# A change to a kernel

A Trainium2 kernel in raw Bass. Each change is traced through the code before it is run; then its result is given, and at the end why.

## The inputs

From the reference program:

~~~python
kernel_name = 'mk_adj_ffn_d1_adj_r2_12a894'
_drawn_inputs = setup_inputs
def setup_inputs(seed: int=0):
    np.random.seed(seed)
    _w = jnp.asarray
    def _rec_inputs():
        import jax
        import jax.numpy as jnp
        _gk = jax.random.key(seed)
        x = -0.0005207 + 1.001 * jax.random.normal(jax.random.fold_in(_gk, 1), (4096, 128), jnp.float32)
        _a = jax.random.bernoulli(jax.random.fold_in(_gk, 2), 0.00195312, (4096, 4096))
        _af = _a.astype(jnp.float32)
        adj = _af
        return (x, adj)
    x, adj = _rec_inputs()
    def _L0_gnn_setup():
        import jax, jax.numpy as jnp
        import numpy as np
        N, M, D = (4096, 4096, 128)
        GAMMA = 0.1
        NEG = -9000000000000000.0
        XAVIER_GAIN = 1.414
        key = jax.random.key(seed)
        k1, k2, k3, k4, k5 = jax.random.split(key, 5)
        input1 = jax.random.normal(k1, (N, D), dtype=jnp.float32)
        input2 = jax.random.normal(k2, (M, D), dtype=jnp.float32)
        adj = (jax.random.uniform(k3, (N, M)) < 0.004).astype(jnp.float32)
        std = XAVIER_GAIN * float(np.sqrt(2.0 / (D + 1)))
        a1 = jax.random.normal(k4, (D, 1), dtype=jnp.float32) * std
        a2 = jax.random.normal(k5, (D, 1), dtype=jnp.float32) * std
        return {'input1': input1, 'input2': input2, 'adj': adj, 'a1': a1, 'a2': a2}
    _L0_gnn_all = _L0_gnn_setup()
    _L0_gnn_in = {k: v for k, v in _L0_gnn_all.items() if k in ('input2', 'a1', 'a2')}
    del _L0_gnn_all
    def _L0_ffn_setup():
        import jax, jax.numpy as jnp
        import numpy as np
        IN_CH = 128
        OUT_CH = 128
        key = jax.random.key(seed)
        kx, kw, kb = jax.random.split(key, 3)
        x = jax.random.normal(kx, (8, 2048, IN_CH), dtype=jnp.float32)
        bound = 1.0 / np.sqrt(IN_CH)
        weight = jax.random.uniform(kw, (OUT_CH, IN_CH), dtype=jnp.float32, minval=-bound, maxval=bound)
        bias = jax.random.uniform(kb, (OUT_CH,), dtype=jnp.float32, minval=-bound, maxval=bound)
        return {'x': x, 'weight': weight, 'bias': bias}
    _L0_ffn_all = _L0_ffn_setup()
    _L0_ffn_in = {k: v for k, v in _L0_ffn_all.items() if k in ('weight', 'bias')}
    del _L0_ffn_all
    return {'x': x, 'adj': adj, 'L0_gnn_input2': _L0_gnn_in['input2'], 'L0_gnn_a1': _L0_gnn_in['a1'], 'L0_gnn_a2': _L0_gnn_in['a2'], 'L0_ffn_weight': _L0_ffn_in['weight'], 'L0_ffn_bias': _L0_ffn_in['bias']}
def setup_inputs(seed=0):
    import zlib
    import numpy as np
    out = dict(_drawn_inputs(seed))
    spreads = {}
    factors = {'L0_ffn_bias': 3.466}
    for name, (base, spread) in spreads.items():
        noise = np.random.default_rng([zlib.crc32(name.encode()), seed]).standard_normal(out[name].shape)
        drawn = base * np.exp(spread * noise) if base else spread * noise
        out[name] = jnp.asarray(drawn.astype(out[name].dtype))
    for name, factor in factors.items():
        out[name] = (out[name] * factor).astype(out[name].dtype)
    return out
~~~

## The kernel

This version passes the check below. Parts that the changes do not touch are left out, as marked.

~~~python
from contextlib import ExitStack
from math import log
import concourse.bass as bass
from concourse import mybir
ALU = mybir.AluOpType
ACT = mybir.ActivationFunctionType
AX = mybir.AxisListType
F32 = mybir.dt.float32
F16 = mybir.dt.float16
I32 = mybir.dt.int32
BF16 = mybir.dt.bfloat16
P = 128
N, M, D = 4096, 4096, 128
TILES = 2
CHUNK = TILES * P
CHUNKS = N // CHUNK
JT = M // P
QUARTERS = 4
QJ = JT // QUARTERS
BUFS = 4
WC = D + 1
EPS = 1e-5
SLOPE = 0.2
GAMMA = 0.1
WSCALE = 4096.0
LOSCALE = 2048.0
STEEP = -1e30
TINY = 1e-30
EPI = 7
PRE = 7
S2_RANGE = 17.0
RANGE_AT = CHUNKS - 2
IN2_LIMIT = 65000.0
IN2_FLOOR = 16.0
NEG = 9e15
GEN = 31
def gnn_ffn(nc, x, adj, in2, a1, a2, w_t, bias, s1_rows, out):
    with ExitStack() as ctx:
        def sb(name, shape, dt):
            return ctx.enter_context(nc.sbuf_tensor(name, shape, dt))
        def ps(name, shape, dt):
            return ctx.enter_context(nc.psum_tensor(name, shape, dt))
        def sem(name):
            return ctx.enter_context(nc.semaphore(name))
        adj_all = sb("adj_all", [P, BUFS, JT, CHUNK], BF16)
        adj_b = [adj_all[:, b, :, :] for b in range(BUFS)]
        stage = adj_all[:, 2:4, :, :].rearrange("p f a b -> p (f a b)").bitcast(F32).rearrange(
            "p (q r) -> p q r", q=QUARTERS)
        plus = [sb(f"plus{b}", [P, JT, CHUNK], BF16) for b in range(2)]
        minus = [sb(f"minus{b}", [P, JT, CHUNK], BF16) for b in range(2)]
        steep = sb("steep", [P, 2, QJ, CHUNK], BF16)
        weights = [sb(f"weights_{k}", [P, JT * 2 * WC], F16) for k in "yuv"]
        w_y, w_u, w_v = [w[:, :].rearrange("p (t a b) -> p t a b", a=2, b=WC) for w in weights]
# ... lines 54 to 60 left out
        xn = late[:, 0, :].rearrange("p (t d) -> p t d", d=D)
        xn_t = late[:, 1, :]
        x1_bias = late[:, 2, :].rearrange("p (t d) -> p t d", d=D)
        o_buf = [late[:, 3 + b, :] for b in range(2)]
# ... lines 65 to 67 left out
        bias_bc = sb("bias_bc", [P, D], F32)
        wt_sb = sb("wt_sb", [P, D], F32)
        ident = sb("ident", [P, P], F32)
        ones = sb("ones", [P, P], F32)
        neg_half = sb("neg_half", [P, TILES], F32)
# ... lines 73 to 89 left out
        pre_s1 = [sb(f"pre_s1_{b}", [P, TILES], F32) for b in range(2)]
# ... lines 91 to 93 left out
        s1_bc = [sb(f"s1_bc{b}", [P, CHUNK], F32) for b in range(2)]
# ... lines 95 to 100 left out
        x1 = [sb(f"x1_{b}", [P, TILES, D], F32) for b in range(2)]
        post_st = sb("post_st", [P, TILES, 6], F32)
        post_mv = sb("post_mv", [P, TILES, 2], F32)
        post_var = sb("post_var", [P, TILES], F32)
        post_rstd = sb("post_rstd", [P, TILES], F32)
# ... lines 106 to 108 left out
        acc_y = [ps(f"acc_y{t}", [P, 512], F32) for t in range(TILES)]
        acc_u = [ps(f"acc_u{t}", [P, 512], F32) for t in range(TILES)]
        acc_v = [ps(f"acc_v{t}", [P, 512], F32) for t in range(TILES)]
        turned = ps("turned", [P, 512], F32)
        small = ps("small", [P, 512], F32)
        xnt_ps = turned[:, 0:CHUNK]
        ffn_ps = small[:, 0:CHUNK]
        spread_ps = small[:, CHUNK:2 * CHUNK]
        outside_ps = small[0:1, CHUNK:CHUNK + 1]
        def as_f32(buf):
            return buf[:, :, :].rearrange("p a b -> p (a b)").bitcast(F32).rearrange(
                "p (q r) -> p q r", q=2)
# ... lines 121 to 135 left out
        xpre_landed = [sem(f"xpre_landed{b}") for b in range(2)]
        xres_landed = [sem(f"xres_landed{b}") for b in range(2)]
        out_stored = [sem(f"out_stored{b}") for b in range(2)]
        s1_stored = [sem(f"s1_stored{b}") for b in range(2)]
        s1_spread = sem("s1_spread")
        s1_ready = sem("s1_ready")
        consts_ready = sem("consts_ready")
        ident_zeroed = sem("ident_zeroed")
        waits_apart = sem("waits_apart")
        range_step = sem("range_step")
        range_ops = sem("range_ops")
        outside_summed = sem("outside_summed")
        outside_ready = sem("outside_ready")
# ... lines 149 to 174 left out
        pre_pool = sem("pre_pool")
        pre_scaled = sem("pre_scaled")
        ac_ready = sem("ac_ready")
        steep_done = sem("steep_done")
        plus_ready = sem("plus_ready")
        minus_ready = sem("minus_ready")
        u_done = sem("u_done")
        tile_done = sem("tile_done")
        num_ready = sem("num_ready")
        epi_step = sem("epi_step")
# ... lines 185 to 187 left out
        tile_left = sem("tile_left")
        post_stats = sem("post_stats")
        post_moments = sem("post_moments")
        post_pool = sem("post_pool")
        xn_ready = sem("xn_ready")
        xn_turned = sem("xn_turned")
        xnt_ready = sem("xnt_ready")
        ffn_done = sem("ffn_done")
        x1b_ready = sem("x1b_ready")
        out_ready = sem("out_ready")
        def cols(tile):
            return slice(tile * P, (tile + 1) * P)
        def run_slots(slot):
            for c in range(CHUNKS):
                slot(c, c % BUFS)
        def landed(n, b):
            return 16 * (n // 2 + 1)
        def adj_in(n, f):
            return 16 * (n // BUFS + 1)
        def inner(c):
            return c >= 1
        def ahead(c, k):
            return c + k < CHUNKS
        def wait_apart(eng, signal, value):
            eng.wait_ge(signal, value)
            eng.sem_inc(waits_apart)
        def range_left(eng):
            eng.wait_ge(outside_ready, 1)
            return eng.value_load(outside[0:1, 0:1], min_val=0, max_val=P)
        block = ctx.enter_context(nc.Block())
        @block.sync
        def _(sp):
            def store_s1(n, b):
                sp.wait_ge(s1_ready, n + 1)
                sp.dma_start(s1_rows[n:n + 1, :], s1_bc[b][0:1, :]).then_inc(s1_stored[b], 16)
            sp.dma_start(a2_bc, a2.partition_broadcast(P)).then_inc(a2_landed, 16)
            sp.dma_start(in2_f[:, 0:QJ, :], in2[:, 0]).then_inc(in2_landed[0], 16)
            sp.dma_start(a1_bc[:, :], a1.partition_broadcast(P)).then_inc(a1_landed, 16)
            sp.dma_start(x_pre[0][:, :, :], x[0]).then_inc(xpre_landed[0], 16)
            for q in range(1, QUARTERS):
                sp.dma_start(in2_f[:, q * QJ:(q + 1) * QJ, :], in2[:, q]).then_inc(in2_landed[q], 16)
            sp.dma_start(x_pre[1][:, :, :], x[1]).then_inc(xpre_landed[1], 16)
            for b in range(2):
                sp.dma_start(x_res[b][:, :, :], x[b]).then_inc(xres_landed[b], 16)
            sp.dma_start(wt_sb[:, :], w_t).then_inc(ffn_w_landed, 16)
            sp.dma_start(bias_bc[:, :], bias.partition_broadcast(P)).then_inc(ffn_w_landed, 16)
            sp.wait_ge(pre_scaled, 1)
            sp.dma_start(x_pre[0][:, :, :], x[2]).then_inc(xpre_landed[0], 16)
            store_s1(0, 0)
            store_s1(1, 1)
            for c in range(CHUNKS):
                b = c % 2
                if c + 3 < CHUNKS:
                    sp.wait_ge(pre_scaled, c + 2)
                    sp.dma_start(x_pre[1 - b][:, :, :], x[c + 3]).then_inc(xpre_landed[1 - b], 16)
                if c + 2 < CHUNKS:
                    sp.wait_ge(y_left, 2 * c + 2)
                    sp.dma_start(x_res[b][:, :, :], x[c + 2]).then_inc(xres_landed[b], 16)
                if c >= 2:
                    sp.wait_ge(out_ready, c - 1)
                    sp.dma_start(out[c - 2], o_buf[b]).then_inc(out_stored[b], 16)
                if c + 2 < CHUNKS:
                    store_s1(c + 2, b)
            sp.wait_ge(out_ready, CHUNKS - 1)
            sp.dma_start(out[CHUNKS - 2], o_buf[CHUNKS % 2]).then_inc(out_stored[CHUNKS % 2], 16)
            last = (CHUNKS - 1) % 2
            sp.wait_ge(out_ready, CHUNKS)
            sp.dma_start(out[CHUNKS - 1], o_buf[last]).then_inc(out_stored[last], 16)
            count = range_left(sp)
            for b in range(2):
                sp.wait_ge(out_stored[b], 16 * CHUNKS // 2)
            for b in range(2):
                sp.wait_ge(s1_stored[b], 16 * CHUNKS // 2)
            with sp.If(count != 0):
                sp.dma_start(gen_in2[:, :, 0:D], in2.rearrange("p q j d -> p (q j) d")).then_inc(gen_weights, 16)
                with sp.Fori(0, CHUNKS) as n:
                    for q in range(QUARTERS):
                        sp.dma_start(stage[:, q, :], adj[n, q]).then_inc(gen_loaded, 16)
                    sp.dma_start(s1_bc[0][:, :], s1_rows[n].partition_broadcast(P)).then_inc(gen_loaded, 16)
                    sp.dma_start(x_res[0][:, :, :], x[n]).then_inc(gen_loaded, 16)
                    sp.wait_ge(gen_step, GEN * n + GEN)
                    sp.dma_start(out[n], o_buf[0]).then_inc(gen_stored, 16)
                    wait_apart(sp, gen_stored, 16 * n + 16)
        @block.gpsimd
        def _(pool):
            nc.gpsimd.memset(ident[:, :], 0.0).then_inc(ident_zeroed, 1)
            nc.gpsimd.memset(ones[:, :], 1.0)
            nc.gpsimd.memset(neg_half[:, :], -0.5)
            pool.wait_ge(ident_zeroed, 1)
            nc.gpsimd.affine_select(out=ident[:, :], in_=ident[:, :], compare_op=ALU.not_equal, fill=1.0,
                                    base=0, pattern=[[-1, P]], channel_multiplier=1).then_inc(consts_ready, 1)
            def load_adj(n):
                for q in range(QUARTERS):
                    nc.gpsimd.dma_start(
                        adj_b[n % BUFS][:, q * QJ:(q + 1) * QJ, :].rearrange("p a b -> p (a b)"),
                        adj[n, q]).then_inc(adj_landed[n % BUFS][q], 16)
            def row_sums(n, b):
                wait_apart(pool, pre_moments, TILES * (n + 1))
                nc.gpsimd.tensor_scalar(pre_var[:, :], pre_mv[:, :, 1], EPS, None,
                                        ALU.add).then_inc(pre_pool, 1)
                pool.wait_ge(pre_pool, PRE * n + 1)
                nc.gpsimd.tensor_tensor(pre_rstd[b][:, :], pre_var[:, :], neg_half[:, :],
                                        ALU.pow).then_inc(pre_pool, 1)
                pool.wait_ge(pre_pool, PRE * n + 2)
                pool.wait_ge(pre_scaled, n + 1)
                if n >= 2:
                    pool.wait_ge(ac_ready, n - 1)
                    pool.wait_ge(s1_spread, n - 1)
                nc.gpsimd.tensor_tensor(pre_s1[b][:, :], pre_dot[b][:, :], pre_rstd[b][:, :],
                                        ALU.mult).then_inc(pre_pool, 1)
            def factors(n, b, first):
                wait_apart(pool, pre_pool, PRE * n + 3)
                if first:
                    pool.wait_ge(g_ready, 1)
                nc.gpsimd.tensor_scalar(pre_h[:, :], pre_s1[b][:, :], g_col[:, 0:1], None,
                                        ALU.add).then_inc(pre_pool, 1)
                wait_apart(pool, pre_pool, PRE * n + 4)
                nc.gpsimd.tensor_scalar(ac_arg[b][:, 0, :], pre_h[:, :], 1.0 - SLOPE, 0.0,
                                        ALU.mult, ALU.min).then_inc(pre_pool, 1)
                nc.gpsimd.tensor_scalar(ac_arg[b][:, 2, :], pre_h[:, :], SLOPE - 1.0, 0.0,
                                        ALU.mult, ALU.min).then_inc(pre_pool, 1)
                wait_apart(pool, pre_pool, PRE * n + 6)
                nc.gpsimd.tensor_scalar(ac_arg[b][:, 1, :], ac_arg[b][:, 0, :], -log(LOSCALE), None,
                                        ALU.add).then_inc(pre_pool, 1)
            def post(n, b):
                wait_apart(pool, post_moments, TILES * (n + 1))
                nc.gpsimd.tensor_scalar(post_var[:, :], post_mv[:, :, 1], EPS, None,
                                        ALU.add).then_inc(post_pool, 1)
                pool.wait_ge(post_pool, 2 * n + 1)
                nc.gpsimd.tensor_tensor(post_rstd[:, :], post_var[:, :], neg_half[:, :],
                                        ALU.pow).then_inc(post_pool, 1)
                if not inner(n):
                    pool.wait_ge(ffn_w_landed, 32)
                else:
                    pool.wait_ge(out_ready, n)
                for t in range(TILES):
                    last_add = nc.gpsimd.tensor_tensor(x1_bias[:, t, :], x1[b][:, t, :], bias_bc[:, :], ALU.add)
                last_add.then_inc(x1b_ready, 1)
# ... lines 326 to 352 left out
            for c in range(CHUNKS):
# ... lines 354 to 358 left out
                if c + BUFS < CHUNKS:
                    pool.wait_ge(y_done, 2 * c + 2)
                    pool.wait_ge(minus_ready, 4 * c + 4)
                    load_adj(c + BUFS)
                if c + 2 < CHUNKS:
                    factors(c + 2, b, False)
            post(CHUNKS - 1, (CHUNKS - 1) % 2)
            with pool.If(range_left(pool) != 0):
                with pool.Fori(0, CHUNKS) as n:
                    wait_apart(pool, gen_step, GEN * n + 23)
                    nc.gpsimd.tensor_scalar(post_var[:, :], post_mv[:, :, 1], EPS, None,
                                            ALU.add).then_inc(gen_step, 1)
                    pool.wait_ge(gen_step, GEN * n + 24)
                    nc.gpsimd.tensor_tensor(post_rstd[:, :], post_var[:, :], neg_half[:, :],
                                            ALU.pow).then_inc(gen_step, 1)
        @block.scalar
        def _(act):
            def sign_tests(n, q, b):
                h = q % 2
                if q >= 2 or n >= 1:
                    act.wait_ge(plus_ready, 4 * n + q - 1)
                for k in range(QJ):
                    jt = q * QJ + k
                    ins = nc.scalar.activation(steep[:, h, k, :], s1_bc[b][:, :], ACT.Relu,
                                               bias=steep_s2[:, jt:jt + 1], scale=STEEP)
                ins.then_inc(steep_done, 1)
            def exps(n, b):
                act.wait_ge(pre_pool, PRE * (n + 1))
                if n >= 2:
                    act.wait_ge(tile_left, 2 * n - 2)
                nc.scalar.activation(ac[b][:, :, :], ac_arg[b][:, :, :], ACT.Exp).then_inc(ac_ready, 1)
            def numerator(n, t, b):
                act.wait_ge(u_done, 2 * n + t + 1)
                act.wait_ge(ac_ready, n + 1)
                nc.scalar.activation(num[t][:, :], acc_u[t][:, 0:WC], ACT.Copy,
                                     scale=ac[b][:, 0, t:t + 1]).then_inc(num_ready, 1)
            def copy_spread(n, b):
                act.wait_ge(s1_spread, n + 1)
                if n >= 2:
                    act.wait_ge(steep_done, 4 * n - 4)
                    act.wait_ge(plus_ready, 4 * n - 4)
                    act.wait_ge(s1_stored[b], landed(n, b) - 16)
                nc.scalar.activation(s1_bc[b][:, :], spread_ps, ACT.Copy).then_inc(s1_ready, 1)
            def copy_turned(n):
                act.wait_ge(xn_turned, n + 1)
                if inner(n):
                    act.wait_ge(ffn_done, n)
                nc.scalar.activation(xn_t, xnt_ps, ACT.Copy).then_inc(xnt_ready, 1)
# ... lines 407 to 410 left out
            def high_u(q):
                act.wait_ge(u_val, q + 1)
                nc.scalar.activation(w_u[:, q * QJ:(q + 1) * QJ, 0, 0:D], val_u[q % 2], ACT.Copy,
                                     scale=1.0 / LOSCALE).then_inc(u_high, 1)
            def high_v(q):
                act.wait_ge(v_val, q + 1)
                nc.scalar.activation(w_v[:, q * QJ:(q + 1) * QJ, 0, 0:D], val_v[q % 2], ACT.Copy,
                                     scale=WSCALE).then_inc(v_high, 1)
            def value_v(q):
                if q >= 2:
                    act.wait_ge(v_low, q - 1)
                for k in range(QJ):
                    jt = q * QJ + k
                    ins = nc.scalar.activation(val_v[q % 2][:, k, :], in2_f[:, jt, :], ACT.Copy,
                                               scale=bd[:, 1, jt:jt + 1])
                ins.then_inc(v_val, 1)
# ... lines 427 to 429 left out
            sign_tests(0, 0, 0)
            act.wait_ge(bd_arg_ready, 2)
            nc.scalar.activation(bd[:, :, :], bd_arg[:, :, :], ACT.Exp).then_inc(bd_ready, 1)
            act.wait_ge(bd_ready, 1)
            for q in range(QUARTERS):
                value_v(q)
# ... lines 436 to 440 left out
                    copy_spread(1, 1)
            exps(0, 0)
            def slot(c, f):
                b = f % 2
                def prepare(q):
                    if ahead(c, 1):
                        if q == 0:
                            act.wait_ge(s1_ready, c + 2)
                        sign_tests(c + 1, q, 1 - b)
                order = [0, 1, "first", "second", 2, 3, "copies"] if c == 0 else \
                    [0, 1, "first", "second", "copies", 2, 3] if c == 1 else \
                    [0, 1, "first", 2, 3, "second", "copies"]
                for step in order:
                    if step == "copies":
                        if ahead(c, 2):
                            copy_spread(c + 2, b)
                        if inner(c):
                            copy_turned(c - 1)
                    elif step == "first":
                        numerator(c, 0, b)
                    elif step == "second":
                        numerator(c, 1, b)
                    else:
                        prepare(step)
                    if step == 3 and ahead(c, 1):
                        exps(c + 1, 1 - b)
            run_slots(slot)
            copy_turned(CHUNKS - 1)
            with act.If(range_left(act) != 0):
                with act.Fori(0, CHUNKS) as n:
                    act.wait_ge(gen_step, GEN * n + 14)
                    for q in range(QUARTERS):
                        ins = nc.scalar.activation(gen_e[q], gen_e[q], ACT.Exp)
                    ins.then_inc(gen_step, 1)
        @block.tensor
        def _(pe):
            def turn(n):
                pe.wait_ge(xn_ready, n + 1)
                if inner(n):
                    pe.wait_ge(xnt_ready, n)
                for t in range(TILES):
                    ins = nc.tensor.transpose(xnt_ps[:, cols(t)], xn[:, t, :], ident[:, :])
                ins.then_inc(xn_turned, 1)
            def spread(n, b):
                pe.wait_ge(pre_pool, PRE * n + 3)
                if n >= 1:
                    pe.wait_ge(s1_ready, n)
                if n >= 4:
                    pe.wait_ge(out_ready, n - 3)
                for t in range(TILES):
                    ins = nc.tensor.matmul(spread_ps[:, cols(t)], pre_s1[b][:, t:t + 1].to_broadcast([P, P]),
                                           ident[:, :], start=True, stop=True)
                ins.then_inc(s1_spread, 1)
            def linear(n):
                pe.wait_ge(xnt_ready, n + 1)
                pe.wait_ge(s1_ready, min(n + 4, CHUNKS))
                if inner(n):
                    pe.wait_ge(out_ready, n)
                if n == RANGE_AT:
                    pe.wait_ge(range_step, 5)
                    nc.tensor.matmul(outside_ps, range_col[:, 6:7], ones[:, 0:1],
                                     start=True, stop=True).then_inc(outside_summed, 1)
                for t in range(TILES):
                    ins = nc.tensor.matmul(ffn_ps[:, cols(t)], xn_t[:, cols(t)], wt_sb[:, :],
                                           start=True, stop=True)
                ins.then_inc(ffn_done, 1)
            def quarter(acc, left, right, t, q):
                for jt in range(q * QJ, (q + 1) * QJ):
                    ins = nc.tensor.matmul(acc[:, 0:2 * WC], left[:, jt, cols(t)],
                                           right[:, jt, :, :].rearrange("p a b -> p (a b)"),
                                           start=(jt == 0), stop=(jt == JT - 1))
                return ins
            def product(acc, left, right, t, ready, c):
                for q in range(QUARTERS):
                    if t == 0:
                        pe.wait_ge(ready, 4 * c + q + 1)
                    ins = quarter(acc, left, right, t, q)
                return ins
            pe.wait_ge(consts_ready, 1)
            spread(0, 0)
            pe.wait_ge(smax_ready, 1)
            nc.tensor.transpose(g_ps[0:1, :], s2_max[:, :], ident[:, :]).then_inc(smax_turned, 1)
            pe.wait_ge(top_ready, 1)
            nc.tensor.matmul(g_bc_ps, ones[0:1, :], top[0:1, :], start=True, stop=True).then_inc(top_spread, 1)
            def y_product(n, t, f):
                pe.wait_ge(y_left, 2 * n + t - 1)
                for q in range(QUARTERS):
                    if t == 0:
                        pe.wait_ge(adj_landed[f][q], adj_in(n, f))
                    ins = quarter(acc_y[t], adj_b[f], w_y, t, q)
                ins.then_inc(y_done, 1)
            def y_quarter(n, q):
                if n and q == 0:
                    pe.wait_ge(y_left, 2 * n)
                pe.wait_ge(adj_landed[n][q], 16)
                for t in range(TILES):
                    ins = quarter(acc_y[t], adj_b[n], w_y, t, q)
                    if q == QUARTERS - 1:
                        ins.then_inc(y_done, 1)
            def masked_quarter(n, q):
                pe.wait_ge(plus_ready, 4 * n + q + 1)
                if not n:
                    pe.wait_ge(u_low, q + 1)
                for t in range(TILES):
                    if n and q == 0:
                        pe.wait_ge(tile_left, t + 1)
                    ins = quarter(acc_u[t], plus[n], w_u, t, q)
                    if q == QUARTERS - 1:
                        ins.then_inc(u_done, 1)
                pe.wait_ge(minus_ready, 4 * n + q + 1)
                if not n:
                    pe.wait_ge(v_low, q + 1)
                for t in range(TILES):
                    ins = quarter(acc_v[t], minus[n], w_v, t, q)
                    if q == QUARTERS - 1:
                        ins.then_inc(tile_done, 1)
# ... lines 557 to 571 left out
            y_quarter(2, 3)
            spread(2, 0)
            def slot(c, f):
                b = f % 2
                if not inner(c):
                    return
                if c == 1:
                    for q in range(QUARTERS):
                        masked_quarter(1, q)
                    spread(3, 1)
                    pe.wait_ge(ffn_w_landed, 32)
                    turn(0)
                else:
                    for t in range(TILES):
                        pe.wait_ge(tile_left, 2 * c + t - 1)
                        product(acc_u[t], plus[b], w_u, t, plus_ready, c).then_inc(u_done, 1)
                        if t == 1:
                            if ahead(c, 2):
                                spread(c + 2, b)
                            turn(c - 1)
                        product(acc_v[t], minus[b], w_v, t, minus_ready, c).then_inc(tile_done, 1)
                if ahead(c, 2):
                    y_product(c + 2, 0, (f + 2) % BUFS)
                linear(c - 1)
                if ahead(c, 2):
                    y_product(c + 2, 1, (f + 2) % BUFS)
            run_slots(slot)
            turn(CHUNKS - 1)
            linear(CHUNKS - 1)
            with pe.If(range_left(pe) != 0):
                pe.wait_ge(gen_ones, 1)
                with pe.Fori(0, CHUNKS) as n:
                    pe.wait_ge(gen_step, GEN * n + 8)
                    for t in range(TILES):
                        ins = nc.tensor.transpose(turned[:, cols(t)], gen_max[:, cols(t)], ident[:, :])
                    ins.then_inc(gen_step, 1)
                    pe.wait_ge(gen_step, GEN * n + 11)
                    nc.tensor.matmul(small[:, 0:CHUNK], ones[:, :], late[:, 0, :],
                                     start=True, stop=True).then_inc(gen_step, 1)
                    pe.wait_ge(gen_step, GEN * n + 15)
                    for acc, left in ((acc_u, gen_e), (acc_y, [stage[:, q, :] for q in range(QUARTERS)])):
# ... lines 613 to 628 left out
        def _(dve):
            def pre_start(n, b):
                dve.wait_ge(xpre_landed[b], landed(n, b))
                if inner(n):
                    dve.wait_ge(pre_pool, PRE * n)
                for t in range(TILES):
                    nc.vector.bn_stats(pre_st[:, t, :], x_pre[b][:, t, :]).then_inc(pre_stats, 1)
                wait_apart(dve, pre_stats, TILES * (n + 1))
                for t in range(TILES):
                    nc.vector.bn_aggr(pre_mv[:, t, :], pre_st[:, t, :]).then_inc(pre_moments, 1)
                if not inner(n):
                    dve.wait_ge(a1_landed, 16)
                for t in range(TILES):
                    dve.wait_ge(pre_moments, TILES * n + t + 1)
                    ins = nc.vector.scalar_tensor_tensor(
                        out=x_pre[b][:, t, :], in0=x_pre[b][:, t, :], scalar=pre_mv[:, t, 0:1], in1=a1_bc[:, :],
                        op0=ALU.subtract, op1=ALU.mult, accum_out=pre_dot[b][:, t:t + 1])
                ins.then_inc(pre_scaled, 1)
            def masks(n, q, b, f):
                qs = slice(q * QJ, (q + 1) * QJ)
                dve.wait_ge(adj_landed[f][q], adj_in(n, f))
                dve.wait_ge(steep_done, 4 * n + q + 1)
                nc.vector.tensor_tensor(plus[b][:, qs, :], adj_b[f][:, qs, :], steep[:, q % 2, :, :],
                                        ALU.is_gt).then_inc(plus_ready, 1)
                dve.wait_ge(plus_ready, 4 * n + q + 1)
                nc.vector.tensor_tensor(minus[b][:, qs, :], adj_b[f][:, qs, :], plus[b][:, qs, :],
                                        ALU.subtract).then_inc(minus_ready, 1)
# ... lines 656 to 672 left out
            def epilogue(n, t, b):
                g = 2 * n + t
                def after(step):
                    dve.wait_ge(epi_step, EPI * g + step)
                dve.wait_ge(num_ready, g + 1)
                nc.vector.scalar_tensor_tensor(out=num2[t][:, :], in0=acc_u[t][:, WC:2 * WC],
                                               scalar=ac[b][:, 1, t:t + 1], in1=num[t][:, :],
                                               op0=ALU.mult, op1=ALU.add).then_inc(epi_step, 1)
                after(1)
                dve.wait_ge(tile_done, g + 1)
                nc.vector.scalar_tensor_tensor(out=num[t][:, :], in0=acc_v[t][:, 0:WC],
                                               scalar=ac[b][:, 2, t:t + 1], in1=num2[t][:, :],
                                               op0=ALU.mult, op1=ALU.add).then_inc(epi_step, 1)
                after(2)
                nc.vector.scalar_tensor_tensor(out=num2[t][:, :], in0=acc_v[t][:, WC:2 * WC],
                                               scalar=ac[b][:, 2, t:t + 1], in1=num[t][:, :],
                                               op0=ALU.mult, op1=ALU.add).then_inc(epi_step, 1)
                after(3)
                nc.vector.tensor_scalar(zc[t][:, 0:1], num2[t][:, D:WC], TINY, None, ALU.max).then_inc(epi_step, 1)
                after(4)
                nc.vector.reciprocal(zc[t][:, 1:2], zc[t][:, 0:1]).then_inc(epi_step, 1)
                after(5)
                nc.vector.tensor_tensor(zc[t][:, 2:3], zc[t][:, 1:2], deg[b][t][:, :], ALU.mult).then_inc(epi_step, 1)
                after(6)
                dve.wait_ge(y_left, g + 1)
                nc.vector.scalar_tensor_tensor(out=x1[b][:, t, :], in0=num2[t][:, 0:D], scalar=zc[t][:, 2:3],
                                               in1=lin2[b][t][:, :], op0=ALU.mult, op1=ALU.add)\
                    .then_inc(epi_step, 1)
                after(7)
                nc.vector.bn_stats(post_st[:, t, :], x1[b][:, t, :]).then_inc(tile_left, 1)
            def post_start(n):
                if inner(n):
                    wait_apart(dve, post_pool, 2 * n)
                wait_apart(dve, tile_left, 2 * n + 2)
                for t in range(TILES):
                    nc.vector.bn_aggr(post_mv[:, t, :], post_st[:, t, :]).then_inc(post_moments, 1)
            def post_end(n, b):
                dve.wait_ge(post_pool, 2 * n + 2)
                dve.wait_ge(post_moments, 2 * n + 2)
                if inner(n):
                    dve.wait_ge(xn_turned, n)
                for t in range(TILES):
                    ins = nc.vector.tensor_scalar(xn[:, t, :], x1[b][:, t, :], post_mv[:, t, 0:1],
                                                  post_rstd[:, t:t + 1], ALU.subtract, ALU.mult)
                ins.then_inc(xn_ready, 1)
            def finish(n, b):
                dve.wait_ge(ffn_done, n + 1)
                dve.wait_ge(x1b_ready, n + 1)
                if n >= 2:
                    dve.wait_ge(out_stored[b], 16 * (n // 2))
                if n == RANGE_AT:
                    dve.wait_ge(outside_summed, 1)
                    nc.vector.tensor_copy(outside[:, :], outside_ps).then_inc(outside_ready, 1)
                nc.vector.tensor_tensor(o_buf[b], ffn_ps, late[:, 2, :],
                                        ALU.add).then_inc(out_ready, 1)
            def range_check(q):
                nc.vector.tensor_reduce(in2_top[:, q:q + 1], w_y[:, q * QJ:(q + 1) * QJ, 0, 0:D], AX.XY, ALU.max,
                                        apply_absolute_value=True).then_inc(range_step, 1)
                if q < QUARTERS - 1:
                    return
                nc.vector.tensor_scalar(range_col[:, 0:1], g_col[:, 0:1], S2_RANGE, None, ALU.subtract)
                nc.vector.tensor_reduce(range_col[:, 1:2], s2[:, :], AX.X, ALU.min).then_inc(range_ops, 1)
                dve.wait_ge(range_step, QUARTERS)
                nc.vector.tensor_reduce(range_col[:, 2:3], in2_top[:, :], AX.X, ALU.max).then_inc(range_ops, 1)
                dve.wait_ge(range_ops, 2)
                nc.vector.tensor_tensor(range_col[:, 3:4], range_col[:, 1:2], range_col[:, 0:1], ALU.is_ge)
                nc.vector.tensor_scalar(range_col[:, 4:5], range_col[:, 2:3], IN2_LIMIT, None, ALU.is_le)
                nc.vector.tensor_scalar(range_col[:, 5:6], range_col[:, 2:3], IN2_FLOOR, None,
                                        ALU.is_ge).then_inc(range_ops, 1)
                dve.wait_ge(range_ops, 3)
                nc.vector.tensor_tensor(range_col[:, 7:8], range_col[:, 3:4], range_col[:, 4:5],
                                        ALU.mult).then_inc(range_ops, 1)
                dve.wait_ge(range_ops, 4)
                nc.vector.tensor_tensor(range_col[:, 0:1], range_col[:, 7:8], range_col[:, 5:6],
                                        ALU.mult).then_inc(range_ops, 1)
                dve.wait_ge(range_ops, 5)
                nc.vector.tensor_scalar(range_col[:, 6:7], range_col[:, 0:1], 0.0, None,
                                        ALU.is_equal).then_inc(range_step, 1)
            nc.vector.memset(w_y[:, :, 0, D:WC], 1.0)
            nc.vector.memset(w_y[:, :, 1, D:WC], 0.0)
            dve.wait_ge(a2_landed, 16)
            for q in range(QUARTERS):
                dve.wait_ge(in2_landed[q], 16)
                for jt in range(q * QJ, (q + 1) * QJ):
                    ins = nc.vector.tensor_tensor_reduce(product_out[:, jt * D:(jt + 1) * D], in2_f[:, jt, :],
                                                         a2_bc, 1.0, 0.0, ALU.mult, ALU.add,
# ... lines 759 to 762 left out
            def low_y(q):
                qs = slice(q * QJ, (q + 1) * QJ)
                dve.wait_ge(wy_high, q + 1)
                nc.vector.scalar_tensor_tensor(out=w_y[:, qs, 1, 0:D], in0=in2_f[:, qs, :], scalar=WSCALE,
                                               in1=w_y[:, qs, 0, 0:D], op0=ALU.mult,
                                               op1=ALU.subtract).then_inc(wy_ready, 1)
            def value_u(q):
                qs = slice(q * QJ, (q + 1) * QJ)
# ... lines 771 to 776 left out
            def low_u(q):
                qs = slice(q * QJ, (q + 1) * QJ)
                dve.wait_ge(u_high, q + 1)
                dve.wait_ge(u_val, q + 1)
                nc.vector.scalar_tensor_tensor(out=w_u[:, qs, 1, 0:D], in0=w_u[:, qs, 0, 0:D], scalar=-LOSCALE,
                                               in1=val_u[q % 2], op0=ALU.mult, op1=ALU.add).then_inc(u_low, 1)
            def low_v(q):
                qs = slice(q * QJ, (q + 1) * QJ)
                dve.wait_ge(v_high, q + 1)
                dve.wait_ge(v_val, q + 1)
                nc.vector.scalar_tensor_tensor(out=w_v[:, qs, 1, 0:D], in0=val_v[q % 2], scalar=WSCALE,
                                               in1=w_v[:, qs, 0, 0:D], op0=ALU.mult,
                                               op1=ALU.subtract).then_inc(v_low, 1)
# ... lines 790 to 821 left out
            def slot(c, f):
                b = f % 2
                if inner(c):
                    if ahead(c, 1):
                        for t in range(TILES):
                            linear_part(c + 1, t, 1 - b)
                    if c >= 2:
                        finish(c - 2, b)
                    post_end(c - 1, 1 - b)
                if ahead(c, 2):
                    pre_start(c + 2, b)
                if c == CHUNKS - 1:
                    for q in range(QUARTERS):
                        range_check(q)
                if not inner(c):
                    dve.wait_ge(u_low, QUARTERS)
                    dve.wait_ge(v_low, QUARTERS)
                order = [0, "first", "second", 1, 2, 3] if c == 0 else \
                    [0, 1, "first", 2, 3, "second"]
                for step in order:
                    if step == "first":
                        epilogue(c, 0, b)
                    elif step == "second":
                        epilogue(c, 1, b)
                    elif ahead(c, 1):
                        masks(c + 1, step, 1 - b, (f + 1) % BUFS)
                post_start(c)
                if not ahead(c, 1):
                    finish(c - 1, 1 - b)
            run_slots(slot)
            last = CHUNKS - 1
            post_end(last, last % 2)
            finish(last, last % 2)
            with dve.If(range_left(dve) != 0):
                dve.wait_ge(gen_weights, 16)
                nc.vector.memset(gen_in2[:, :, D:WC], 1.0).then_inc(gen_ones, 1)
                with dve.Fori(0, CHUNKS) as n:
                    quarters = range(QUARTERS)
                    def after(step):
                        dve.wait_ge(gen_step, GEN * n + step)
# ... lines 862 to 955 left out
def kernel(x, adj, L0_gnn_input2, L0_gnn_a1, L0_gnn_a2, L0_ffn_weight, L0_ffn_bias):
# ... lines 957 to 972 left out
    aps = [nc.dram_tensor(name, a.shape, F32, kind="ExternalInput").ap() for name, a in arrays.items()]
    s1_rows = nc.dram_tensor("s1_rows", (CHUNKS, CHUNK), F32, kind="Internal").ap()
    out = nc.dram_tensor("out", (CHUNKS, P, TILES * D), F32, kind="ExternalOutput").ap()
# ... lines 976 to 979 left out
~~~

## The check

Each version is built for the chip and then run in the instruction-level simulator with its race detector on. The run must end, and the outputs must be finite and agree with the reference within bounds. A version can fail by a data race, a semaphore race, a deadlock, NaN or inf, wrong values, a read of memory that it has not written, or a refusal by the build. The simulator fills memory that was never written with NaN and refuses most reads of bytes that still belong to an earlier tile. The race detector takes semaphore waits and drains, with what follows from them, as order. Queue order serves between TensorE's matmuls and transposes, except in the row-tile case below; on another engine it does not order a compute instruction's write after an earlier compute instruction's read, whatever the distance. It also counts as data races, when nothing orders them, two engines on one PSUM bank and 32-partition quadrant, reads included; two matmuls from different row tiles of one tiling mode into one bank and quadrant; and two Pool instructions in which different Q7 cores both read or both write the same 16 partitions, the cores being counted from each operand's start partition. A wait on an engine's compute instruction covers its earlier compute instructions. Most reads of SBUF or PSUM bytes last written under another tensor's name are refused, padding included.

## Change 1, to the kernel above

~~~diff
--- before.py
+++ after.py
@@ -34,6 +34,7 @@
 IN2_FLOOR = 16.0
 NEG = 9e15
 GEN = 31
+SPREAD = 5
 def gnn_ffn(nc, x, adj, in2, a1, a2, w_t, bias, s1_rows, out):
     with ExitStack() as ctx:
         def sb(name, shape, dt):
@@ -139,6 +140,7 @@
         s1_stored = [sem(f"s1_stored{b}") for b in range(2)]
         s1_spread = sem("s1_spread")
         s1_ready = sem("s1_ready")
+        s1_landed = [sem(f"s1_landed{b}") for b in range(2)]
         consts_ready = sem("consts_ready")
         ident_zeroed = sem("ident_zeroed")
         waits_apart = sem("waits_apart")
@@ -202,6 +204,8 @@
                 slot(c, c % BUFS)
         def landed(n, b):
             return 16 * (n // 2 + 1)
+        def s1_in(n, b):
+            return 16 * ((n - b) // 2 - (SPREAD - b + 1) // 2 + 1)
         def adj_in(n, f):
             return 16 * (n // BUFS + 1)
         def inner(c):
@@ -218,8 +222,16 @@
         @block.sync
         def _(sp):
             def store_s1(n, b):
-                sp.wait_ge(s1_ready, n + 1)
-                sp.dma_start(s1_rows[n:n + 1, :], s1_bc[b][0:1, :]).then_inc(s1_stored[b], 16)
+                if n < SPREAD:
+                    sp.wait_ge(s1_ready, n + 1)
+                    sp.dma_start(s1_rows[n:n + 1, :], s1_bc[b][0:1, :]).then_inc(s1_stored[b], 16)
+                else:
+                    sp.wait_ge(pre_pool, PRE * n + 3)
+                    sp.dma_start(s1_rows[n].rearrange("(t p) -> p t", p=P), pre_s1[b][:, :],
+                                 allow_slow_non_contiguous=True).then_inc(s1_stored[b], 16)
+                    sp.wait_ge(s1_stored[b], landed(n, b))
+                    sp.wait_ge(steep_done, 4 * n - 4)
+                    sp.dma_start(s1_bc[b][:, :], s1_rows[n].partition_broadcast(P)).then_inc(s1_landed[b], 16)
             sp.dma_start(a2_bc, a2.partition_broadcast(P)).then_inc(a2_landed, 16)
             sp.dma_start(in2_f[:, 0:QJ, :], in2[:, 0]).then_inc(in2_landed[0], 16)
             sp.dma_start(a1_bc[:, :], a1.partition_broadcast(P)).then_inc(a1_landed, 16)
@@ -251,11 +263,12 @@
             sp.wait_ge(out_ready, CHUNKS - 1)
             sp.dma_start(out[CHUNKS - 2], o_buf[CHUNKS % 2]).then_inc(out_stored[CHUNKS % 2], 16)
             last = (CHUNKS - 1) % 2
-            sp.wait_ge(out_ready, CHUNKS)
-            sp.dma_start(out[CHUNKS - 1], o_buf[last]).then_inc(out_stored[last], 16)
+            for t in range(TILES):
+                sp.wait_ge(out_ready, CHUNKS + t)
+                sp.dma_start(out[CHUNKS - 1][:, cols(t)], o_buf[last][:, cols(t)]).then_inc(out_stored[last], 16)
             count = range_left(sp)
             for b in range(2):
-                sp.wait_ge(out_stored[b], 16 * CHUNKS // 2)
+                sp.wait_ge(out_stored[b], 16 * CHUNKS // 2 + (16 if b == last else 0))
             for b in range(2):
                 sp.wait_ge(s1_stored[b], 16 * CHUNKS // 2)
             with sp.If(count != 0):
@@ -292,7 +305,9 @@
                 pool.wait_ge(pre_scaled, n + 1)
                 if n >= 2:
                     pool.wait_ge(ac_ready, n - 1)
-                    pool.wait_ge(s1_spread, n - 1)
+                    pool.wait_ge(s1_spread, min(n - 1, SPREAD))
+                    if n - 2 >= SPREAD:
+                        pool.wait_ge(s1_stored[b], landed(n, b) - 16)
                 nc.gpsimd.tensor_tensor(pre_s1[b][:, :], pre_dot[b][:, :], pre_rstd[b][:, :],
                                         ALU.mult).then_inc(pre_pool, 1)
             def factors(n, b, first):
@@ -362,7 +377,23 @@
                     load_adj(c + BUFS)
                 if c + 2 < CHUNKS:
                     factors(c + 2, b, False)
-            post(CHUNKS - 1, (CHUNKS - 1) % 2)
+            def last_rstd(n, t):
+                wait_apart(pool, post_moments, TILES * n + t + 1)
+                nc.gpsimd.tensor_scalar(post_var[:, t:t + 1], post_mv[:, t, 1:2], EPS, None,
+                                        ALU.add).then_inc(post_pool, 1)
+                pool.wait_ge(post_pool, 2 * n + 2 * t + 1)
+                nc.gpsimd.tensor_tensor(post_rstd[:, t:t + 1], post_var[:, t:t + 1], neg_half[:, t:t + 1],
+                                        ALU.pow).then_inc(post_pool, 1)
+            def last_bias(n, t, b):
+                wait_apart(pool, epi_step, EPI * (2 * n + t) + EPI)
+                nc.gpsimd.tensor_tensor(x1_bias[:, t, :], x1[b][:, t, :], bias_bc[:, :], ALU.add)\
+                    .then_inc(x1b_ready, 1)
+            last = CHUNKS - 1
+            last_rstd(last, 0)
+            pool.wait_ge(out_ready, last)
+            last_bias(last, 0, last % 2)
+            last_bias(last, 1, last % 2)
+            last_rstd(last, 1)
             with pool.If(range_left(pool) != 0):
                 with pool.Fori(0, CHUNKS) as n:
                     wait_apart(pool, gen_step, GEN * n + 23)
@@ -444,15 +475,18 @@
                 b = f % 2
                 def prepare(q):
                     if ahead(c, 1):
-                        if q == 0:
+                        if q == 0 and c + 1 < SPREAD:
                             act.wait_ge(s1_ready, c + 2)
+                        elif q == 0:
+                            act.wait_ge(s1_landed[1 - b], s1_in(c + 1, 1 - b))
                         sign_tests(c + 1, q, 1 - b)
                 order = [0, 1, "first", "second", 2, 3, "copies"] if c == 0 else \
                     [0, 1, "first", "second", "copies", 2, 3] if c == 1 else \
-                    [0, 1, "first", 2, 3, "second", "copies"]
+                    [0, 1, "first", 2, 3, "second", "copies"] if ahead(c, 1) else \
+                    ["first", "copies", "second"]
                 for step in order:
                     if step == "copies":
-                        if ahead(c, 2):
+                        if c + 2 < SPREAD:
                             copy_spread(c + 2, b)
                         if inner(c):
                             copy_turned(c - 1)
@@ -465,7 +499,11 @@
                     if step == 3 and ahead(c, 1):
                         exps(c + 1, 1 - b)
             run_slots(slot)
-            copy_turned(CHUNKS - 1)
+            for t in range(TILES):
+                act.wait_ge(xn_turned, CHUNKS + t)
+                if t == 0:
+                    act.wait_ge(ffn_done, CHUNKS - 1)
+                nc.scalar.activation(xn_t[:, cols(t)], xnt_ps[:, cols(t)], ACT.Copy).then_inc(xnt_ready, 1)
             with act.If(range_left(act) != 0):
                 with act.Fori(0, CHUNKS) as n:
                     act.wait_ge(gen_step, GEN * n + 14)
@@ -493,7 +531,7 @@
                 ins.then_inc(s1_spread, 1)
             def linear(n):
                 pe.wait_ge(xnt_ready, n + 1)
-                pe.wait_ge(s1_ready, min(n + 4, CHUNKS))
+                pe.wait_ge(s1_ready, min(n + 4, SPREAD))
                 if inner(n):
                     pe.wait_ge(out_ready, n)
                 if n == RANGE_AT:
@@ -504,10 +542,10 @@
                     ins = nc.tensor.matmul(ffn_ps[:, cols(t)], xn_t[:, cols(t)], wt_sb[:, :],
                                            start=True, stop=True)
                 ins.then_inc(ffn_done, 1)
-            def quarter(acc, left, right, t, q):
+            def quarter(acc, left, right, t, q, width=2 * WC):
                 for jt in range(q * QJ, (q + 1) * QJ):
-                    ins = nc.tensor.matmul(acc[:, 0:2 * WC], left[:, jt, cols(t)],
-                                           right[:, jt, :, :].rearrange("p a b -> p (a b)"),
+                    ins = nc.tensor.matmul(acc[:, 0:width], left[:, jt, cols(t)],
+                                           right[:, jt, :, :].rearrange("p a b -> p (a b)")[:, 0:width],
                                            start=(jt == 0), stop=(jt == JT - 1))
                 return ins
             def product(acc, left, right, t, ready, c):
@@ -527,14 +565,14 @@
                 for q in range(QUARTERS):
                     if t == 0:
                         pe.wait_ge(adj_landed[f][q], adj_in(n, f))
-                    ins = quarter(acc_y[t], adj_b[f], w_y, t, q)
+                    ins = quarter(acc_y[t], adj_b[f], w_y, t, q, WC + D)
                 ins.then_inc(y_done, 1)
             def y_quarter(n, q):
                 if n and q == 0:
                     pe.wait_ge(y_left, 2 * n)
                 pe.wait_ge(adj_landed[n][q], 16)
                 for t in range(TILES):
-                    ins = quarter(acc_y[t], adj_b[n], w_y, t, q)
+                    ins = quarter(acc_y[t], adj_b[n], w_y, t, q, WC + D)
                     if q == QUARTERS - 1:
                         ins.then_inc(y_done, 1)
             def masked_quarter(n, q):
@@ -575,6 +613,19 @@
                 b = f % 2
                 if not inner(c):
                     return
+                if not ahead(c, 1):
+                    pe.wait_ge(tile_left, 2 * c - 1)
+                    product(acc_u[0], plus[b], w_u, 0, plus_ready, c).then_inc(u_done, 1)
+                    product(acc_v[0], minus[b], w_v, 0, minus_ready, c).then_inc(tile_done, 1)
+                    turn(c - 1)
+                    pe.wait_ge(tile_left, 2 * c)
+                    product(acc_u[1], plus[b], w_u, 1, plus_ready, c).then_inc(u_done, 1)
+                    linear(c - 1)
+                    for q in range(QUARTERS - 1):
+                        quarter(acc_v[1], minus[b], w_v, 1, q)
+                    turn_tile(0)
+                    quarter(acc_v[1], minus[b], w_v, 1, QUARTERS - 1).then_inc(tile_done, 1)
+                    return
                 if c == 1:
                     for q in range(QUARTERS):
                         masked_quarter(1, q)
@@ -586,7 +637,7 @@
                         pe.wait_ge(tile_left, 2 * c + t - 1)
                         product(acc_u[t], plus[b], w_u, t, plus_ready, c).then_inc(u_done, 1)
                         if t == 1:
-                            if ahead(c, 2):
+                            if c + 2 < SPREAD:
                                 spread(c + 2, b)
                             turn(c - 1)
                         product(acc_v[t], minus[b], w_v, t, minus_ready, c).then_inc(tile_done, 1)
@@ -595,9 +646,21 @@
                 linear(c - 1)
                 if ahead(c, 2):
                     y_product(c + 2, 1, (f + 2) % BUFS)
+            def turn_tile(t):
+                pe.wait_ge(xn_ready, CHUNKS + t)
+                if t == 0:
+                    pe.wait_ge(xnt_ready, CHUNKS - 1)
+                nc.tensor.transpose(xnt_ps[:, cols(t)], xn[:, t, :], ident[:, :]).then_inc(xn_turned, 1)
+            def linear_tile(t):
+                pe.wait_ge(xnt_ready, CHUNKS + t)
+                if t == 0:
+                    pe.wait_ge(out_ready, CHUNKS - 1)
+                nc.tensor.matmul(ffn_ps[:, cols(t)], xn_t[:, cols(t)], wt_sb[:, :],
+                                 start=True, stop=True).then_inc(ffn_done, 1)
             run_slots(slot)
-            turn(CHUNKS - 1)
-            linear(CHUNKS - 1)
+            linear_tile(0)
+            turn_tile(1)
+            linear_tile(1)
             with pe.If(range_left(pe) != 0):
                 pe.wait_ge(gen_ones, 1)
                 with pe.Fori(0, CHUNKS) as n:
@@ -749,7 +812,6 @@
                 nc.vector.tensor_scalar(range_col[:, 6:7], range_col[:, 0:1], 0.0, None,
                                         ALU.is_equal).then_inc(range_step, 1)
             nc.vector.memset(w_y[:, :, 0, D:WC], 1.0)
-            nc.vector.memset(w_y[:, :, 1, D:WC], 0.0)
             dve.wait_ge(a2_landed, 16)
             for q in range(QUARTERS):
                 dve.wait_ge(in2_landed[q], 16)
@@ -830,9 +892,19 @@
                     post_end(c - 1, 1 - b)
                 if ahead(c, 2):
                     pre_start(c + 2, b)
-                if c == CHUNKS - 1:
-                    for q in range(QUARTERS):
-                        range_check(q)
+                if c >= RANGE_AT - QUARTERS and c < RANGE_AT:
+                    range_check(c - RANGE_AT + QUARTERS)
+                if not ahead(c, 1):
+                    epilogue(c, 0, b)
+                    last_moments(c, 0)
+                    last_normal(c, 0, b)
+                    finish(c - 1, 1 - b)
+                    epilogue(c, 1, b)
+                    last_moments(c, 1)
+                    last_finish(c, 0, b)
+                    last_normal(c, 1, b)
+                    last_finish(c, 1, b)
+                    return
                 if not inner(c):
                     dve.wait_ge(u_low, QUARTERS)
                     dve.wait_ge(v_low, QUARTERS)
@@ -846,12 +918,26 @@
                     elif ahead(c, 1):
                         masks(c + 1, step, 1 - b, (f + 1) % BUFS)
                 post_start(c)
-                if not ahead(c, 1):
-                    finish(c - 1, 1 - b)
+            def last_moments(n, t):
+                if t == 0:
+                    wait_apart(dve, post_pool, 2 * n)
+                wait_apart(dve, tile_left, 2 * n + t + 1)
+                nc.vector.bn_aggr(post_mv[:, t, :], post_st[:, t, :]).then_inc(post_moments, 1)
+            def last_normal(n, t, b):
+                dve.wait_ge(post_pool, 2 * n + 2 * t + 2)
+                dve.wait_ge(post_moments, 2 * n + t + 1)
+                if t == 0:
+                    dve.wait_ge(xn_turned, n)
+                nc.vector.tensor_scalar(xn[:, t, :], x1[b][:, t, :], post_mv[:, t, 0:1],
+                                        post_rstd[:, t:t + 1], ALU.subtract, ALU.mult).then_inc(xn_ready, 1)
+            def last_finish(n, t, b):
+                dve.wait_ge(ffn_done, n + t + 1)
+                dve.wait_ge(x1b_ready, n + t + 1)
+                if t == 0:
+                    dve.wait_ge(out_stored[b], 16 * (n // 2))
+                nc.vector.tensor_tensor(o_buf[b][:, cols(t)], ffn_ps[:, cols(t)], x1_bias[:, t, :],
+                                        ALU.add).then_inc(out_ready, 1)
             run_slots(slot)
-            last = CHUNKS - 1
-            post_end(last, last % 2)
-            finish(last, last % 2)
             with dve.If(range_left(dve) != 0):
                 dve.wait_ge(gen_weights, 16)
                 nc.vector.memset(gen_in2[:, :, D:WC], 1.0).then_inc(gen_ones, 1)
~~~

### Trace

1. Hunks in order.
- `SPREAD = 5`; new semaphores `s1_landed[2]`; new `s1_in`.
- SP: `store_s1` for n >= 5 stores `pre_s1[b]` to `s1_rows[n]`, then loads it broadcast into `s1_bc[b]`. The final out store is split by tile, and the final `out_stored` wait is raised.
- Pool: `row_sums` waits altered; `post(15)` replaced by `last_rstd`/`last_bias`.
- ACT: `s1_landed` wait, new slot 15 order, fewer `copy_spread`, last `xn_t` copy split.
- PE: `linear` wait capped at 5; y products narrowed to 257 columns; slot 15 rewritten; `turn_tile`, `linear_tile`.
- DVE: memset of `w_y[:, :, 1, D:WC]` removed; `range_check` spread over slots; slot 15 rewritten with `last_*`.

2. Counts of `s1_in`. For n=5, b=1: 2 - 2 + 1 = 1, so 16. For n=6, b=0: 3 - 3 + 1 = 1, so 16. For n=15, b=1: 7 - 2 + 1 = 6, so 96; loads 5, 7, 9, 11, 13, 15 number six.

3. Is the DRAM row laid out as before? `spread` puts `pre_s1[p,t]` at column t*128+p. The new store uses `rearrange("(t p) -> p t", p=P)`, so element (p,t) goes to t*128+p. Both sides are [128, 2]. It is 4-byte strided traffic, slow but small, and carries `allow_slow_non_contiguous=True`. The DMA touches DRAM and SBUF only. The broadcast load is issued after `s1_stored[b] >= landed(n, b)`; for n=5 that is 48, reached only when stores 1, 3 and 5 have all landed. The Trainium skill's page on DMA bandwidth and descriptors says queue order does not order a DMA that reads what another wrote, while the full semaphore count does. The row is therefore complete.

4. Can the load overwrite `s1_bc[b]` while it is read? Readers for n-2 are `sign_tests(n-2)`, ended by `steep_done` 4(n-1) = 4n-4, exactly the wait. The old store of row 3 reads `s1_bc[1]`, and is included in the 48; row 4 is included in 64 for n=6. The old ACT write precedes those sign tests.

5. Can `pre_s1[b]` be rewritten too early? `row_sums(6)` waits `s1_spread` 5, which covers `spread(4)`. `row_sums(7)` waits `s1_stored[1] >= 48`, covering store 5; `row_sums(8)` waits 64, covering store 6. Its Pool readers are covered by `ac_ready` n-1. No overlap remains.

6. Could a semaphore be met by mixed increments? `s1_stored[1]`: store 5 may be issued with store 3 in flight, yet nobody then waits for 32, since `copy_spread(5)` is gone. `copy_spread(4)` waits 32 on b=0 before store 4 can be issued. Load 7 on `s1_landed[1]` follows `steep_done` 24, after ACT passed the wait for load 5.

7. Does SP now stall in a cycle? SP slot c waits for `pre_pool` 7(c+2)+3, produced in Pool slot c from `pre_start(c+2)`, whose x tile was issued in SP slot c-1. `steep_done` 4c+4 comes from ACT slot c-1. ACT needs the row at slot c+1. Out store c-2 precedes these in the SP slot. No back edge appears.

8. `s1_ready` stops at 5: `copy_spread(0..4)`. `spread(4)` comes at PE slot 2, `copy_spread(4)` at ACT slot 2. `linear(0)` waits 4, `linear(1)` and later wait 5; none asks for more. Bank `small` sees no spread afterwards.

9. Narrowed y. Columns 0..256 hold high D, ones, low D. The one omitted is 257, `[1, D]` of each pair, whose memset is removed. `range_check` and `low_y` touch only 0:D. `linear_part`, which reads `acc_y`, is left out; `lin2[b][t][:, :]` paired with `num2[t][:, 0:D]` is D wide and `deg` is one column, consistent with column 257 not being used.

10. Range check. Quarters run in slots 10, 11, 12, 13; `range_step` reaches 5 in slot 13. `linear(14)` in PE slot 15 waits 5. The copy of `outside_ps` happens in `finish(14)` after `outside_summed` and `ffn_done` 15; the next write to bank `small` is `linear_tile(0)`, behind `out_ready` 15.

11. Slot 15, PE: `tile_left` 29, then acc_u[0] (`u_done` 31), acc_v[0] (`tile_done` 31), `turn(14)`, `tile_left` 30, acc_u[1] (32), `linear(14)`, three quarters of acc_v[1], `turn_tile(0)`, last quarter. The transpose writes bank `turned`, so the group in acc_v[1] keeps its bits.
ACT: numerator 0, `copy_turned(14)` (xn_turned 15, ffn_done 14), numerator 1. `linear(14)` needs xnt_ready 15, which ACT gives without needing u_done 32.
DVE: epilogue 30, moments (31), normal 0, `finish(14)`, epilogue 31. `turn_tile(0)` needs `xn_ready` 16, which needs only tile 0 work and `post_pool` 32; Pool gives that before its wait on `out_ready` 15. No cycle.

12. Tail counts. `last_bias` waits 7*30+7 = 217 and 7*31+7 = 224, the `x1` writes. `x1b_ready` goes 16, 17. `last_rstd(1)` gives 33, 34; `last_normal(1)` waits 34. `x1_bias` is rewritten after `out_ready` 15, when `finish(14)` has read it.

13. WAR questions. `post_mv[:, 0]` was read by `post_end(14)` on DVE; the wait for `tile_left` 31, a later DVE instruction, covers it. `post_rstd[:, 0]` is rewritten after `post_moments` 31, later than that read. `post_var` follows `post_pool` 30 through DVE. `xn[:, 0]` waits `xn_turned` 15.

14. Bank overlap at the end: may `linear_tile(1)` write `small` while `last_finish(0)` reads it? It comes after `turn_tile(1)`, which waits `xn_ready` 17 from `last_normal(1)`, issued after `last_finish(0)` on DVE, so the read is covered. `turn_tile(1)` against ACT's read of `turned`: PE passed `xnt_ready` 16 in `linear_tile(0)`. `turn_tile(0)` waits `xnt_ready` 15. ACT overwrites `xn_t` after `ffn_done` 15.

15. Output: `o_buf[1]` waits `out_stored[1]` 112, seven stores. SP stores halves at `out_ready` 16 and 17; final count 112+32 = 144 = 128+16, an all-complete value. New closures are defined before `run_slots`.

16. No fault was found. The riskiest new access is the `last_finish(0)` read of `small` beside `linear_tile(1)`, closed by `pe.wait_ge(xn_ready, CHUNKS + t)`. The remaining doubt is the unseen `linear_part`. The forecast is a pass.

Verdict before the run: it passes the check (chance of passing: 86 in 100).

### Result

The version passed the check. It also gave the right result on a Trainium2 chip.

## Why change 1 passed

A near version deadlocked:

~~~text
DeadlockException: Deadlock detected!
simulate(): machine quiescent with 5 timeline(s) still parked — deadlock:
  Core 0: DVE waits for PL, PL waits for DVE.
  The program has branches, so an instruction said to be still to come may never run.
  Core 0: DVE is stuck at I-7070 (EventSemaphore, just before kernel.py:928): post_pool (Sem184) is 30 and must be >= 32. PL I-847 (TensorScalarPtr, kernel.py:387) would add 1, but comes 3 instructions after I-843, where PL is stuck; 3 more instructions would add to it.
[cut]
~~~

From that version to this one:

~~~diff
--- before.py
+++ after.py
@@ -378,10 +378,5 @@
                 if c + 2 < CHUNKS:
                     factors(c + 2, b, False)
-            def last_post(n, t, b):
-                if t == 0:
-                    pool.wait_ge(out_ready, n)
-                wait_apart(pool, epi_step, EPI * (2 * n + t) + EPI)
-                nc.gpsimd.tensor_tensor(x1_bias[:, t, :], x1[b][:, t, :], bias_bc[:, :], ALU.add)\
-                    .then_inc(x1b_ready, 1)
+            def last_rstd(n, t):
                 wait_apart(pool, post_moments, TILES * n + t + 1)
                 nc.gpsimd.tensor_scalar(post_var[:, t:t + 1], post_mv[:, t, 1:2], EPS, None,
@@ -390,6 +385,14 @@
                 nc.gpsimd.tensor_tensor(post_rstd[:, t:t + 1], post_var[:, t:t + 1], neg_half[:, t:t + 1],
                                         ALU.pow).then_inc(post_pool, 1)
-            for t in range(TILES):
-                last_post(CHUNKS - 1, t, (CHUNKS - 1) % 2)
+            def last_bias(n, t, b):
+                wait_apart(pool, epi_step, EPI * (2 * n + t) + EPI)
+                nc.gpsimd.tensor_tensor(x1_bias[:, t, :], x1[b][:, t, :], bias_bc[:, :], ALU.add)\
+                    .then_inc(x1b_ready, 1)
+            last = CHUNKS - 1
+            last_rstd(last, 0)
+            pool.wait_ge(out_ready, last)
+            last_bias(last, 0, last % 2)
+            last_bias(last, 1, last % 2)
+            last_rstd(last, 1)
             with pool.If(range_left(pool) != 0):
                 with pool.Fori(0, CHUNKS) as n:
~~~

The tail could most easily have broken in the order of Pool's work against DVE's. In slot 15 DVE runs `last_normal(c, 0, b)` before `finish(c - 1, 1 - b)`. The former waits `post_pool` >= 2*15 + 2 = 32, and the latter gives `out_ready` 15. Here Pool calls `last_rstd(last, 0)`, which raises `post_pool` from 30 to 32, and only then `pool.wait_ge(out_ready, last)`. `last_rstd` itself needs only `post_moments` 31, which DVE gives before it stops at `last_normal`.

The near version's `last_post` put `pool.wait_ge(out_ready, n)` first. Pool waited for `finish(14)`, DVE for the two `post_pool` increments behind that wait. The message shows this: `post_pool` is 30 and must be >= 32, with Pool's next increment, I-847, behind I-843. I-843 is likely the `out_ready` wait. The message does not name its semaphore, but the `epi_step` 217 of tile 0 is already given by then.

The wait still stands before `last_bias`, so `x1_bias` is not overwritten while `finish(14)` reads it. The deciding rule comes from code and message: each queue stops at its unmet wait, so an increment behind that wait cannot satisfy another engine.

The trace in hindsight. The forecast was right. Step 11 decided it: Pool gives `post_pool` 32 "before its wait on `out_ready` 15", exactly the order whose reverse deadlocked.

One claim there is false: `xn_ready` 16 "needs only tile 0 work and `post_pool` 32". `last_normal` with t = 0 also waits `xn_turned` 15, given by `turn(14)`, which PE issues before `turn_tile(0)`, so no cycle follows.

Step 7 places `row_sums(c+2)` in Pool slot c, a call in left-out lines. Step 9 leans on the left-out `linear_part`. The pass settles both doubts for this run: no hang, and correct values without column 257. Step 16 ranks the `small` bank read as riskiest; the near run shows that the Pool order was at least as fragile.

To carry over. When a kernel's tail is split by tile and one engine's work is reordered, list for each wait on another engine whether that engine's needed increment sits behind a wait for something the first engine issues later. Here that means `post_pool` 32 against `out_ready` 15.
